# A change to a kernel

A Trainium2 kernel in raw Bass. Each change is traced through the code before it is run; then its result is given, and at the end why.

## The inputs

The reference program's inputs, by name, type and shape:

~~~text
x: float32 [16, 256, 256]
ctx_1024: float32 [16, 256, 256]
g_xattn: float32 [1]
g_ffn: float32 [1]
L0_xattn_w_q: float32 [256, 256]
L0_xattn_b_q: float32 [256]
L0_xattn_w_k: float32 [256, 256]
L0_xattn_b_k: float32 [256]
L0_xattn_w_v: float32 [256, 256]
L0_xattn_b_v: float32 [256]
L0_xattn_w_o: float32 [256, 256]
L0_xattn_b_o: float32 [256]
L0_ffn_conf_w: float32 [8, 256]
L0_ffn_conf_b: float32 [8]
L0_ffn_gate_w: float32 [8, 1024, 256]
L0_ffn_up_w: float32 [8, 1024, 256]
L0_ffn_down_w: float32 [8, 256, 1024]
L0_ffn_wealth: float32 [8]
~~~

## The kernel

This version passes the check below. Parts that the changes do not touch are left out, as marked.

~~~python
import concourse.bass as bass
from concourse import mybir
from contextlib import ExitStack
BATCHES, SEQ, D = 16, 256, 256
HEADS, DK = 16, 16
EXPERTS, INNER = 8, 1024
P = 128
TOKENS = BATCHES * SEQ
HC = D // P
QT = SEQ // P
SLOT = 32
GROUPS = HEADS * SLOT // P
HPG = P // SLOT
STACK = 64
HPP = P // STACK
HPAIRS = HEADS // HPP
SHIFT = 3 * DK
# ... lines 18 to 26 left out
BLOCKS = P // DK // HPP
# ... lines 28 to 30 left out
WCOLS = 3 * HC * INNER
EPS = 1e-5
FAR = -3.0e38
fp32 = mybir.dt.float32
# ... lines 35 to 39 left out
def build_program(nc, x, ctxT, wq, wk, wv, wo, bq, bk, bv, bo, confT, conf_b, wealth, g_attn, g_ffn,
                  gate_T, up_T, down_T, ident, tri, expert_row, expert_no, token_no, ones_at, pick_rows, pad_rows, out):
    disp = nc.dram_tensor("dispatched", [EXPERTS * REGION, ROW], fp32, kind="Internal").ap()
    with ExitStack() as keep:
        def sb(stack, name, shape, dt=fp32):
            return stack.enter_context(nc.sbuf_tensor(name, shape, dt))
        def sem(name):
            return keep.enter_context(nc.semaphore(name))
# ... lines 48 to 51 left out
        tiles = sb(keep, "tiles", [P, EXPERTS], i32)
# ... lines 53 to 60 left out
        attention_stage(nc, sb, sem, load_third, stage, disp, out, x, ctxT, wq, wk, wv, wo,
                        bq, bk, bv, bo, confT, conf_b, wealth, g_attn, g_ffn, ident, tri,
                        expert_row, expert_no, token_no, ones_at, pick_rows, pad_rows, idn, pads, s_padded, counts, tiles)
        expert_stage(nc, sb, sem, load_third, disp, out, idn, tiles, stage, s_stage, s_hi, s_split, s_padded)
class Alone:
    def __init__(self, eng, name, seen):
        self.eng, self.seen, self.register = eng, seen, eng.alloc_register(name)
    def wait_ge(self, semaphore, value):
        if not isinstance(value, int):
            self.eng.reg_mov(self.register, value)
            value = self.register
        self.eng.wait_ge(*self.seen)
        self.eng.wait_ge(semaphore, value)
def attention_stage(nc, sb_in, sem, load_third, stage, disp, out, x, ctxT, wq, wk, wv, wo,
                    bq, bk, bv, bo, confT, conf_b, wealth, g_attn, g_ffn, ident, tri,
                    expert_row, expert_no, token_no, ones_at, pick_rows, pad_rows, idn, pads, s_padded, counts, tiles):
    with ExitStack() as own:
        def sb(name, shape, dt=fp32):
            return sb_in(own, name, shape, dt)
        x_all = sb("x_all", [P, BATCHES, QT, D])
        cT = [sb(f"ctxT{i}", [P, HC, SEQ]) for i in range(2)]
        wq_s = sb("wq_s", [P, HC, D])
        wk_s = sb("wk_s", [P, HC, D])
        wv_s = sb("wv_s", [P, HC, D])
        wo_s = sb("wo_s", [P, HC, D])
        bq_s = sb("bq_s", [P, HC])
        bk_s = sb("bk_s", [P, HC])
        bv_s = sb("bv_s", [P, D])
        bo_s = sb("bo_s", [P, D])
        conf_s = sb("conf_s", [P, HC, EXPERTS])
        cb_s = sb("cb_s", [P, QT, EXPERTS])
        wealth_s = sb("wealth_s", [P, QT, EXPERTS])
        eoff = sb("eoff", [P, QT, EXPERTS])
        eno = sb("eno", [P, QT, EXPERTS])
        tok = sb("tok", [P, BATCHES * QT], i32)
        tri_s = sb("tri_s", [P, P])
        before = sb("before", [P, P], f32r)
        ones = sb("ones", [P, P], f32r)
        gates = sb("gates", [P, 2])
        tg = sb("tg", [P, 2])
        minus_half = sb("minus_half", [P, QT])
        stats = sb("stats", [P, QT, 6])
        mv = sb("mv", [P, QT, 2])
        rstd = sb("rstd", [P, QT])
        shift = sb("shift", [P, QT])
        stats2 = sb("stats2", [P, QT, 6])
        mv2 = sb("mv2", [P, QT, 2])
        rstd2 = sb("rstd2", [P, QT])
        shift2 = sb("shift2", [P, QT])
        xn = sb("xn", [P, QT, D])
        xT = sb("xT", [P, HC, SEQ])
        dense = {what: sb(f"{what}_dense", [P, HC, SEQ]) for what in "QK"}
        high = {what: sb(f"{what}_high", [P, HC, SEQ], f32r) for what in "QK"}
# ... lines 114 to 120 stand in the diff
        v = [sb(f"values{i}", [P, QT, HEADS, SLOT]) for i in range(2)]
        probs = [sb(f"probs{i}", [P, HPG, QT, SEQ]) for i in range(2)]
        oS = sb("oS", [P, GROUPS, SEQ])
        rsum = sb("rsum", [P, QT, HEADS])
        on = sb("on", [P, QT, D])
        oT = sb("oT", [P, HC, SEQ])
        row = [sb(f"row{i}", [P, QT, ROW]) for i in range(2)]
        x2T = sb("x2T", [P, HC, SEQ])
        z = sb("z", [P, QT, EXPERTS])
        ez = sb("ez", [P, QT, EXPERTS])
        bids = sb("bids", [P, QT, EXPERTS])
        t8 = sb("t8", [P, QT, EXPERTS])
        u8 = sb("u8", [P, QT, EXPERTS])
        bqs = sb("bqs", [P, HC])
        m1 = sb("m1", [P, QT, EXPERTS])
        m2 = sb("m2", [P, QT, EXPERTS])
        m12 = sb("m12", [P, QT, EXPERTS], f32r)
        macc = sb("macc", [P, EXPERTS], f32r)
        v1 = sb("v1", [P, QT])
        v2 = sb("v2", [P, QT])
        r1 = sb("r1", [P, QT])
        dv = sb("dv", [P, QT])
        ed = sb("ed", [P, QT])
        w1 = sb("w1", [P, QT])
        s8 = sb("s8", [P, QT, EXPERTS])
        sum2 = sb("sum2", [P, QT])
        c8 = sb("c8", [P, QT, EXPERTS])
        w2 = sb("w2", [P, QT])
        posf = sb("posf", [P, 2, QT])
        posi = sb("posi", [P, 2, QT], i32)
        scores = own.enter_context(nc.psum_tensor("scores", [P, HPP * QT, SEQ], fp32))
        maxps = own.enter_context(nc.psum_tensor("maxps", [P, 2, QT, SEQ], fp32))
        pv = own.enter_context(nc.psum_tensor("pv", [P, 512], fp32))
        misc = own.enter_context(nc.psum_tensor("misc", [P, MISC, 2, 256], fp32))
        names = """x_loaded x_rest_loaded ctx_loaded consts_loaded pads_loaded pads_stored consts_made constants_ready
            misc_written ln_stats ln_chain ln_scaled ln_done ln2_chain ln2_stats ln2_scaled
            ln2_done bias_added q_split k_split high_chain unit_written unit_read first_loaded picks_loaded picks_ready half_made shifted max_scored max_taken pv_done pv_read
            sums_inverted x2_stored sigmoid_half_ready route_chain masks_ready second_ready
            rows_chain rows_ready scattered count_chain counted values_made
            scale_chain scale2_chain""".split()
        s = {n: sem(n) for n in names}
        misc_read = [sem(f"misc_read{n}") for n in range(MISC)]
        AHEAD, NEXT, LATE = ["K", "TX", "Q"], ["V", "MT"], ["RK"]
        BACK = ["TO0", "TO1", "TN", "WO", "TX2", "LG"]
        FULL = ["V", "TO0", "TO1", "K", "TX", "TN", "WO", "RK", "Q", "TX2", "MT", "LG"]
        class Use:
            def __init__(self, order, before, rounds=None):
                self.order, self.before = order, before
                self.phase, self.rounds = (before % MISC, before // MISC) if rounds is None else (0, rounds)
            def place(self, what):
                n = self.phase + self.order.index(what)
                return n % MISC, self.rounds + n // MISC
# ... lines 173 to 197 left out
        PRO0 = Use(["TX", "K", "Q"], 0)
        PRO1 = Use(["V", "TX", "K", "Q", "MT"], after_all(PRO0))
        def without(*parts):
            return [n for n in FULL if not any(n in part for part in parts)]
# ... lines 202 to 204 left out
        assert before2 % MISC == 0 and len(FULL) % MISC == 0
        def full_use(b):
            rounds = len(FULL) // MISC
            return Use(FULL, b * len(FULL) + (before2 - 2 * len(FULL)), b * rounds + (before2 // MISC - 2 * rounds))
        ITER14 = Use(without(AHEAD), after_all(full_use(BATCHES - 3)))
        ITER15 = Use(without(AHEAD, NEXT), after_all(ITER14))
        EPILOGUE = Use(without(AHEAD, NEXT), after_all(ITER15))
        EPILOGUE2 = Use(LATE + ["COUNT"], after_all(EPILOGUE))
        def over_batches(eng, body):
            body(0, 0, ITER0, True, True, False, False)
            body(1, 1, ITER1, True, True, True, False)
            with eng.Fori(1, BATCHES // 2 - 1) as i:
                for b, par in ((i * 2, 0), (i * 2 + 1, 1)):
                    body(b, par, full_use(b), True, True, True, True)
            body(BATCHES - 2, 0, ITER14, False, True, True, True)
            body(BATCHES - 1, 1, ITER15, False, False, True, True)
        def of_batch(b, t):
            return x_all[:, bass.ds(b, 1), t, :].rearrange("p o d -> p (o d)")
        def is_first(b):
            return isinstance(b, int) and b == 0
        def chain(eng, name, each, b, behind=0, start=0):
            n = [start]
            def link(instruction):
                n[0] += 1
                assert n[0] <= each
                instruction.then_inc(s[name], 1)
                if n[0] - start > behind:
                    eng.wait_ge(s[name], b * each + n[0] - behind)
            return link
        def pad_experts(eng, experts):
            eng.wait_ge(s["pads_loaded"], 16)
            eng.wait_ge(s["counted"], 1)
            for e in experts:
                n = eng.value_load(counts[0:1, e:e + 1], min_val=0, max_val=TOKENS)
                eng.dma_start(disp[bass.ds(n + e * REGION, TILE)].rearrange("(t p) d -> p t d", p=P),
                              pads[:].unsqueeze(1).to_broadcast([P, TT, ROW])).then_inc(s_padded[min(e, 1)], 16)
        block = own.enter_context(nc.Block())
        @block.sync
        def _(sp):
            def load_x(b, loaded="x_loaded"):
                sp.dma_start(x_all[:, b], x[b].rearrange("(t p) d -> p t d", p=P)).then_inc(s[loaded], 16)
            def load(of_all, name):
                for to, of in of_all:
                    sp.dma_start(to, of).then_inc(s[name], 16)
            def load_ctx(b, par):
                if not is_first(b):
                    sp.wait_ge(s["ctx_loaded"], b * 16)
                sp.dma_start(cT[par][:], ctxT[bass.ds(b, 1)].rearrange("o (c p) s -> p (o c) s", p=P)).then_inc(s["ctx_loaded"], 16)
            load_x(0)
            first = ((idn[:], ident), (wk_s[:], wk.rearrange("(c p) n -> p c n", p=P)), (bk_s[:], bk),
                     (wq_s[:], wq.rearrange("(c p) n -> p c n", p=P)), (bq_s[:], bq), (ones_row[:], ones_at))
            assert len(first) == NFIRST
# ... lines 257 to 263 stand in the diff
            consts = ((wv_s[:], wv.rearrange("(c p) n -> p c n", p=P)), (bv_s[:], bv),
                      (gates[:, 0:1], g_attn), (gates[:, 1:2], g_ffn), (bo_s[:], bo),
                      (wo_s[:], wo.rearrange("(c p) n -> p c n", p=P)),
                      (conf_s[:], confT.rearrange("(c p) n -> p c n", p=P)), (cb_s[:], conf_b),
                      (wealth_s[:], wealth), (eoff[:], expert_row), (eno[:], expert_no),
                      (tri_s[:], tri), (tok[:], token_no))
            assert len(consts) == NCONST
            load(consts, "consts_loaded")
            load(((pads[:], pad_rows),), "pads_loaded")
            def store_shift(b, par, use):
                use.read(sp, "MT")
                for u in range(HPP):
                    row_ = u * STACK + SHIFT
                    sp.dma_start(q[par][row_:row_ + 1].bitcast(fp32), max_rows[u * HPAIRS:(u + 1) * HPAIRS].bitcast(fp32)).then_inc(s["shifted"], 16)
            for b in range(2, BATCHES):
                load_x(b, "x_rest_loaded")
            store_shift(0, 0, PRO1)
            sp.wait_ge(s["pads_loaded"], 16)
            sp.dma_start(out[TOKENS:], pads[:, 0:D]).then_inc(s["pads_stored"], 16)
            def store_residual(b, use):
                use.read(sp, "WO")
                sp.dma_start(out[bass.ds(b * SEQ, SEQ)].rearrange("(t p) d -> p t d", p=P),
                             x_all[:, bass.ds(b, 1)].rearrange("p o t d -> p (o t) d")).then_inc(s["x2_stored"], 16)
            def body(b, par, use, ahead, nxt, back, late):
                if ahead:
                    sp.wait_ge(s["misc_written"], use.before)
                    load_ctx(b + 2, par)
                if back:
                    store_residual(b - 1, use)
                if nxt:
                    store_shift(b + 1, 1 - par, use)
            over_batches(sp, body)
            store_residual(BATCHES - 1, EPILOGUE)
            pad_experts(sp, range(0, EXPERTS, 2))
            sp.wait_ge(s["x2_stored"], 16 * BATCHES)
            sp.wait_ge(s["pads_stored"], 16)
        @block.tensor
        def _(pe):
            mm = nc.tensor.matmul
            def turn(source, what, use):
                use.free(pe, what)
                for t in range(QT):
                    for c in range(HC):
                        last = nc.tensor.transpose(use.bank(what)[:, c, t * P:(t + 1) * P], source[:, t, c * P:(c + 1) * P], idn[:])
                last.then_inc(s["misc_written"], 1)
            def turn_x(b, use):
                pe.wait_ge(s["ln_done"], b * QT + QT)
                turn(xn, "TX", use)
            def project(weights, source, what, use):
                use.free(pe, what)
                for o in range(HC):
                    for c in range(HC):
                        last = mm(use.bank(what)[:, o, :], weights[:, c, o * P:(o + 1) * P], source[:, c, :], start=c == 0, stop=c == HC - 1)
                last.then_inc(s["misc_written"], 1)
            def project_q(use):
                use.read(pe, "TX")
                project(wq_s, xT, "Q", use)
            def project_k(b, par, use):
                pe.wait_ge(s["ctx_loaded"], b * 16 + 16)
                project(wk_s, cT[par], "K", use)
            def project_v(par, use):
                use.free(pe, "V")
                for t in range(QT):
                    for c in range(HC):
                        last = mm(use.bank("V")[:, t, :], cT[par][:, c, t * P:(t + 1) * P], wv_s[:, c, :], start=c == 0, stop=c == HC - 1)
                last.then_inc(s["misc_written"], 1)
            def write_unit(n):
                if not (isinstance(n, int) and n == 0):
                    pe.wait_ge(s["unit_read"], n)
            def stack(b, what, c, n):
# ... lines 334 to 342 stand in the diff
                    pe.wait_ge(s["unit_read"], units)
                if not (is_first(b) and pair == 0):
                    pe.wait_ge(s["max_taken"], b * HPAIRS + pair)
                for t in range(QT):
                    for u in range(HPP):
                        r = slice(u * STACK, u * STACK + SHIFT)
                        last = mm(maxps[:, u, t, :], q[par][r, pair, t * P:(t + 1) * P], k[par][r, pair, :], start=True, stop=True)
                last.then_inc(s["max_scored"], 1)
            def turn_maxima(b, use):
                pe.wait_ge(s["max_taken"], b * HPAIRS + HPAIRS)
                use.free(pe, "MT")
                for t in range(QT):
                    last = nc.tensor.transpose(use.bank("MT")[0:HEADS, 0, t * P:(t + 1) * P], max_neg[:, t, :], idn[:])
                last.then_inc(s["misc_written"], 1)
            def score(b, par, pair):
                if pair == 0:
                    pe.wait_ge(s["shifted"], b * (16 * HPP) + 16 * HPP)
                write_unit(unit(b, f"S{pair}"))
                for t in range(QT):
                    for u in range(HPP):
                        r = slice(u * STACK, (u + 1) * STACK)
                        last = mm(scores[:, u * QT + t, :], k[par][r, pair, t * P:(t + 1) * P], q[par][r, pair, :],
                                  start=True, stop=True)
                last.then_inc(s["unit_written"], 1)
            def weigh(b, par, g):
                pe.wait_ge(s["unit_read"], unit(b, f"S{2 * g + 1}") + 1)
                if not (is_first(b) and g == 0):
                    pe.wait_ge(s["pv_read"], b * GROUPS + g)
                for t in range(QT):
                    for j in range(HPG):
                        last = mm(pv[j * SLOT:(j + 1) * SLOT, 0:SEQ], v[par][:, t, g * HPG + j, :], probs[g % 2][:, j, t, :],
                                  start=t == 0, stop=t == QT - 1)
                last.then_inc(s["pv_done"], 1)
            def turn_heads(b, t, use):
                if t == 0:
                    pe.wait_ge(s["pv_read"], b * GROUPS + GROUPS)
                use.free(pe, f"TO{t}")
                for g in range(GROUPS):
                    last = nc.tensor.transpose(use.bank(f"TO{t}")[:, g // 2, (g % 2) * P:(g % 2 + 1) * P], oS[:, g, t * P:(t + 1) * P], idn[:])
                last.then_inc(s["misc_written"], 1)
            def turn_normed(use):
                use.read(pe, "TO1")
                turn(on, "TN", use)
            def attn_out(use):
                use.read(pe, "TN")
                use.free(pe, "WO")
                for t in range(QT):
                    for c in range(HC):
                        last = mm(use.bank("WO")[:, t, :], oT[:, c, t * P:(t + 1) * P], wo_s[:, c, :], start=c == 0, stop=c == HC - 1)
                last.then_inc(s["misc_written"], 1)
            def turn_x2(b, par, use):
                pe.wait_ge(s["ln2_done"], b * QT + QT)
                turn(row[par], "TX2", use)
            def logits(use):
                use.read(pe, "TX2")
                use.free(pe, "LG")
                for t in range(QT):
                    for c in range(HC):
                        last = mm(use.bank("LG")[:, t, 0:EXPERTS], x2T[:, c, t * P:(t + 1) * P], conf_s[:, c, :], start=c == 0, stop=c == HC - 1)
                last.then_inc(s["misc_written"], 1)
            def ranks(b, use):
                pe.wait_ge(s["masks_ready"], b + 1)
                use.free(pe, "RK")
                for t in range(QT):
                    mm(use.bank("RK")[:, t, 0:EXPERTS], before[:], m12[:, t, :], start=True, stop=False)
                    if t == 1:
                        mm(use.bank("RK")[:, t, 0:EXPERTS], ones[:], m12[:, 0, :], start=False, stop=False)
                    last = mm(use.bank("RK")[:, t, 0:EXPERTS], ones[:], macc[:], start=False, stop=True)
# ... lines 411 to 500 left out
            mm(EPILOGUE2.bank("COUNT")[:, 0, 0:EXPERTS], ones[:], macc[:], start=True, stop=True).then_inc(s["misc_written"], 1)
        @block.scalar
        def _(act):
            def exps(b, pair):
# ... lines 505 to 508 left out
                at = pair % 2 * HPP
                nc.scalar.activation(probs[g % 2][:, at:at + HPP].rearrange("p u t s -> p (u t) s"), scores[:],
                                     ACT.Exp).then_inc(s["unit_read"], 1)
            def read_stack(par, what, c, n):
                to, bias = (q, 0.0) if what == "Q" else (k, ones_row[:, 0:1])
                act.wait_ge(s["unit_written"], n + 1)
                nc.scalar.activation(to[par][:, c * BLOCKS:(c + 1) * BLOCKS, :], scores[:], ACT.Identity,
# ... lines 516 to 531 left out
            def read_dense(b, what, bias, scale, use):
                use.written(act, what)
                if not is_first(b):
                    act.wait_ge(s["q_split" if what == "Q" else "k_split"], b)
                for c in range(HC):
                    last = nc.scalar.activation(dense[what][:, c, :], use.bank(what)[:, c, :], ACT.Identity, bias=bias[:, c:c + 1], scale=scale)
                last.then_inc(use.freed(what), 1)
            def read_q(b, use):
                read_dense(b, "Q", bqs, DK ** -0.5, use)
            def read_k(b, use):
                read_dense(b, "K", bk_s, 1.0, use)
            def read_pv(b, g):
                act.wait_ge(s["pv_done"], b * GROUPS + (g + 1))
                nc.scalar.activation(oS[:, g, :], pv[:, 0:SEQ], ACT.Copy).then_inc(s["pv_read"], 1)
# ... lines 546 to 551 left out
            def high_part(b, what, use):
# ... lines 553 to 555 left out
                nc.scalar.activation(high[what][:], dense[what][:], ACT.Copy).then_inc(s["high_chain"], 1)
            act.wait_ge(s["first_loaded"], 16 * NFIRST)
            nc.scalar.activation(bqs[:], bq_s[:], ACT.Copy, scale=DK ** -0.5).then_inc(s["consts_made"], 1)
            act.wait_ge(s["consts_made"], 1)
            for b, use in ((0, PRO0), (1, PRO1)):
# ... lines 561 to 563 left out
                high_part(b, "K", use)
                read_q(b, use)
                high_part(b, "Q", use)
# ... lines 567 to 616 left out
        @block.vector
        def _(dve):
# ... lines 619 to 638 left out
            def norm_heads(b, t, use):
                use.written(dve, f"TO{t}")
                heads = use.bank(f"TO{t}")[:].rearrange("p a (h c) -> p (a h) c", c=SLOT)
                V.reciprocal(rsum[:, t, :], heads[:, :, DK]).then_inc(s["sums_inverted"], 1)
                dve.wait_ge(s["sums_inverted"], b * QT + (t + 1))
                V.tensor_tensor(on[:, t, :].rearrange("p (h d) -> p h d", d=DK), heads[:, :, 0:DK],
                                rsum[:, t, :].unsqueeze(2).to_broadcast([P, HEADS, DK]), ALU.mult).then_inc(use.freed(f"TO{t}"), 1)
# ... lines 646 to 660 left out
            def read_v(par, use):
                use.written(dve, "V")
                for t in range(QT):
                    last = V.tensor_tensor(v[par][:, t, :, 0:DK], use.bank("V")[:, t, :].rearrange("p (h d) -> p h d", d=DK),
                                           bv_s[:].rearrange("p (h d) -> p h d", d=DK), ALU.add)
                last.then_inc(use.freed("V"), 1)
            def maxima(b, pair):
                dve.wait_ge(s["max_scored"], b * HPAIRS + (pair + 1))
                to = max_neg[:].rearrange("p t (u n) -> p u t n", u=HPP)[:, :, :, pair]
                V.tensor_reduce(to, maxps[:], AX.X, ALU.max, negate=True).then_inc(s["max_taken"], 1)
            def read_maxima(b, use):
                use.written(dve, "MT")
                if not is_first(b):
                    dve.wait_ge(s["shifted"], b * (16 * HPP))
                V.tensor_copy(max_rows[:], use.bank("MT")[0:HEADS, 0, :]).then_inc(use.freed("MT"), 1)
            def read_logits(b, use):
                use.written(dve, "LG")
                V.tensor_tensor(z[:], use.bank("LG")[:, :, 0:EXPERTS], cb_s[:], ALU.add).then_inc(use.freed("LG"), 1)
            def first_choice(b):
                dve.wait_ge(s["sigmoid_half_ready"], b + 1)
                link = chain(dve, "route_chain", 14, b)
                link(V.tensor_scalar(t8[:], ez[:], 1.0, None, ALU.add))
                link(V.reciprocal(u8[:], t8[:]))
                link(V.tensor_tensor(bids[:], u8[:], wealth_s[:], ALU.mult))
                link(V.tensor_reduce(v1[:], bids[:], AX.X, ALU.max))
                link(V.tensor_tensor(t8[:], bids[:], spread(v1), ALU.is_equal))
                link(V.scalar_tensor_tensor(u8[:], t8[:], -float(EXPERTS), eno[:], ALU.mult, ALU.add))
                link(V.tensor_reduce(r1[:], u8[:], AX.X, ALU.min))
                link(V.tensor_tensor(m1[:], u8[:], spread(r1), ALU.is_equal))
            def second_choice(b):
                link = chain(dve, "route_chain", 14, b, start=8)
                link(V.scalar_tensor_tensor(bids[:], m1[:], FAR, bids[:], ALU.mult, ALU.add))
                link(V.tensor_reduce(v2[:], bids[:], AX.X, ALU.max))
                V.tensor_tensor(dv[:], v2[:], v1[:], ALU.subtract)
                link(V.tensor_tensor(t8[:], bids[:], spread(v2), ALU.is_equal))
                link(V.scalar_tensor_tensor(u8[:], t8[:], -float(EXPERTS), eno[:], ALU.mult, ALU.add))
                link(V.tensor_reduce(r1[:], u8[:], AX.X, ALU.min))
                link(V.tensor_tensor(m2[:], u8[:], spread(r1), ALU.is_equal))
                V.tensor_tensor(m12[:], m1[:], m2[:], ALU.add).then_inc(s["masks_ready"], 1)
            def positions(b, par, use):
                use.written(dve, "RK")
                if not is_first(b):
                    dve.wait_ge(s["scattered"], b * (16 * 2 * QT))
                V.tensor_tensor(u8[:], use.bank("RK")[:, :, 0:EXPERTS], eoff[:], ALU.add).then_inc(use.freed("RK"), 1)
                use.read(dve, "RK")
                dve.wait_ge(s["second_ready"], b + 1)
                link = chain(dve, "rows_chain", 14, b, behind=1)
                link(V.tensor_tensor(t8[:], m1[:], u8[:], ALU.mult))
                link(V.tensor_tensor(s8[:], m2[:], u8[:], ALU.mult))
                link(V.tensor_reduce(posf[:, 0, :], t8[:], AX.X, ALU.add))
                link(V.tensor_reduce(posf[:, 1, :], s8[:], AX.X, ALU.add))
                link(V.tensor_scalar(sum2[:], ed[:], 1.0, None, ALU.add))
                link(V.tensor_copy(posi[:], posf[:]))
                link(V.reciprocal(v1[:], sum2[:]))
                link(V.tensor_copy(row[par][:, :, TOKCOL:TOKCOL + 1].bitcast(i32),
                                   tok[:, bass.ds(b * QT, QT)].unsqueeze(2)))
                link(V.tensor_scalar(w1[:], v1[:], tg[:, 1:2], None, ALU.mult))
                link(V.tensor_tensor(macc[:], macc[:].bitcast(fp32), m12[:, 0, :].bitcast(fp32), ALU.add))
                link(V.tensor_tensor(w2[:], w1[:], ed[:], ALU.mult))
                link(V.tensor_tensor(macc[:], macc[:].bitcast(fp32), m12[:, 1, :].bitcast(fp32), ALU.add))
                link(V.tensor_tensor(t8[:], m1[:], spread(w1), ALU.mult))
                link(V.tensor_tensor(c8[:], m2[:], spread(w2), ALU.mult))
                dve.wait_ge(s["rows_chain"], b * 14 + 14)
                V.tensor_tensor(row[par][:, :, COMB:COMB + EXPERTS], t8[:], c8[:], ALU.add).then_inc(s["rows_ready"], 1)
            def rest_part(b, what):
                dve.wait_ge(s["high_chain"], b * 2 + (1 if what == "K" else 2))
                V.tensor_tensor(rest[what][:], dense[what][:], high[what][:].bitcast(fp32),
# ... lines 728 to 737 stand in the diff
            V.memset(v[1][:], 1.0)
            V.memset(macc[:].bitcast(fp32), 0.0)
            rest_part(0, "K")
            for rows in row:
                V.memset(rows[:, :, D:], 0.0)
            rest_part(0, "Q")
            V.memset(ones[:].bitcast(fp32), 1.0).then_inc(s["constants_ready"], 1)
            dve.wait_ge(s["constants_ready"], 1)
            dve.wait_ge(s["consts_loaded"], 16 * NCONST)
            dve.wait_ge(s["consts_made"], 2)
            V.tensor_copy(before[:], tri_s[:])
            read_v(0, PRO1)
            for pair in range(HPAIRS):
                maxima(0, pair)
                if pair == 1:
                    rest_part(1, "K")
                if pair == 2:
                    rest_part(1, "Q")
            read_maxima(0, PRO1)
            def body(b, par, use, ahead, nxt, back, late):
                def max_of_next(pair):
                    if nxt:
                        maxima(b + 1, pair)
                if ahead:
                    stats_x(b + 2)
                if nxt:
                    read_v(1 - par, use)
                max_of_next(0)
                if back:
                    norm_heads(b - 1, 0, use)
                max_of_next(1)
                if back:
                    norm_heads(b - 1, 1, use)
                max_of_next(2)
                if late:
                    first_choice(b - 2)
                max_of_next(3)
                if late:
                    second_choice(b - 2)
                if back:
                    residual(b - 1, use)
                max_of_next(4)
                if late:
                    positions(b - 2, par, use)
                max_of_next(5)
                max_of_next(6)
                max_of_next(7)
                if nxt:
                    read_maxima(b + 1, use)
                if back:
                    read_logits(b - 1, use)
            over_batches(dve, body)
# ... lines 790 to 806 left out
        @block.gpsimd
        def _(pool):
# ... lines 809 to 823 left out
            def split(b, what, use, units):
# ... lines 825 to 827 left out
                G.tensor_copy(high[what][:], dense[what][:]).then_inc(s["high_chain"], 1)
                alone.wait_ge(s["high_chain"], b * 2 + (1 if what == "K" else 2))
                G.tensor_tensor(rest[what][:], dense[what][:], high[what][:].bitcast(fp32),
                                ALU.subtract).then_inc(s["q_split" if what == "Q" else "k_split"], 1)
# ... lines 832 to 851 left out
            def body(b, par, use, ahead, nxt, back, late):
                if ahead:
                    scale_x(b + 2)
                    split(b + 2, "K", use, units_before(b) + (UNITS.index("K1") + 1 - len(UNITS)))
                if back:
                    scale_of(b - 1, "scale2_chain", "ln2_stats", mv2, rstd2, shift2, "ln2_scaled")
                if ahead:
                    split(b + 2, "Q", use, units_before(b))
# ... lines 860 to 868 left out
def expert_stage(nc, sb_in, sem, load_third, disp, out, idn, tiles, stage, s_stage, s_hi, s_split, s_padded):
    with ExitStack() as own:
        def sb(name, shape, dt=fp32):
            return sb_in(own, name, shape, dt)
# ... lines 873 to 876 left out
        x_hi = sb("x_hi", [P, HC, TILE], f32r)
        x_lo = sb("x_lo", [P, HC, TILE], f32r)
        x_full = sb("x_full", [P, HC, FIRST])
# ... lines 880 to 890 left out
        turned = own.enter_context(nc.psum_tensor("turned", [P, HC, TILE], fp32))
# ... lines 892 to 914 left out
        def part(n, half):
            start = n * third + half * (third // 2)
            return slice(start, start + third // 2)
        def weights(of, mat):
            return of[:, mat * third:(mat + 1) * third].rearrange("p (c n) -> p c n", c=IC if mat == 2 else HC)
        def wait_stage(eng, e, n):
            eng.wait_ge(s_stage[e % STAGES][n], 16 * (e // STAGES + 1))
        def over_tiles(eng, name, first, rest, before_rest=None):
            r = eng.alloc_register(name)
            eng.reg_mov(r, 0)
            for e in range(EXPERTS):
# ... lines 926 to 928 left out
                with eng.If(count > 0):
                    if before_rest:
                        before_rest(e)
                    with eng.Fori(0, count) as j:
                        done = eng.snap(r)
                        rest(e, j, done, done + (e + 1))
                        eng.reg_add(r, r, 1)
            return eng.snap(r)
        def over_tiles_hinted(eng, name, first, rest, before_rest):
# ... lines 938 to 940 left out
            for e in range(EXPERTS):
# ... lines 942 to 948 left out
                with nc.body(body, valid_engines=[eng.engine]):
                    before_rest(e)
                    with eng.Fori(0, count) as j:
                        done = eng.snap(r)
                        rest(e, j, done, done + (e + 1))
# ... lines 954 to 958 left out
        block = own.enter_context(nc.Block())
        @block.sync
        def _(sp):
# ... lines 962 to 969 left out
            def rest(e, j, r, n):
                sp.wait_ge(s_noted, n)
                load_rows(j * TILE + (e * REGION + FIRST))
            done = over_tiles(sp, "sp_count", first, rest)
            sp.wait_ge(s_noted, done + EXPERTS)
            load_rows(0)
        @block.tensor
        def _(pe):
            mm = nc.tensor.matmul
            def turn_rows(after_load):
                pe.wait_ge(s_rows, after_load)
                for t in range(TT):
                    for c in range(HC):
                        last = nc.tensor.transpose(turned[:, c, t * P:(t + 1) * P], xg[:, t, c * P:(c + 1) * P], idn[:])
                last.then_inc(s_turned, 1)
            def gate_up(pair, n):
                pe.wait_ge(s_made, n * PAIRS + (pair + 1))
                for mat, bank in ((0, gate[pair % 2]), (1, up[pair % 2])):
                    for i in range(2):
                        cols = slice((2 * pair + i) * P, (2 * pair + i + 1) * P)
                        terms = [(w, r, c) for w, r in ((hi, x_hi), (hi, x_lo), (lo, x_hi)) for c in range(HC)]
                        for m, (w, r, c) in enumerate(terms):
                            last = mm(bank[:, i, :], weights(w, mat)[:, c, cols], r[:, c, :],
                                      start=m == 0, stop=m == len(terms) - 1)
                last.then_inc(s_pair, 1)
            def contract(pair, r_before, n):
# ... lines 996 to 998 left out
                for i in (2 * pair, 2 * pair + 1):
                    for t in range(TT):
                        for m, (r, w) in enumerate(((h_hi, hi), (h_lo, hi), (h_hi, lo))):
                            last = mm(down[t][:, 0:D], r[:, i, t * P:(t + 1) * P], weights(w, 2)[:, i, :],
# ... lines 1003 to 1005 left out
            def rest(e, j, r, n):
# ... lines 1007 to 1019 left out
            def first_gate_up(e, half, n):
                pe.wait_ge(s_made, n * PAIRS + (half + 1))
                w = stages[e % STAGES]
                for mat, bank in ((0, gate[half]), (1, up[half])):
                    if half == 0:
                        wait_stage(pe, e, mat)
                    for c in range(HC):
                        last = mm(bank[:].rearrange("p a b -> p (a b)"), x_full[:, c, :],
                                  weights(w, mat)[:, c, half * (INNER // 2):(half + 1) * (INNER // 2)],
                                  start=c == 0, stop=c == HC - 1)
                last.then_inc(s_pair, 2)
            def flip_h(e, half, n):
                pe.wait_ge(s_made, n * PAIRS + (2 * half + 4))
                if 2 * e + half > 0:
                    pe.wait_ge(s_flipped, 2 * e + half)
                for i in range(IC // 2):
                    last = nc.tensor.transpose(flip[:, i, :], h[half][:].rearrange("p a b -> p (a b)")[:, i * P:(i + 1) * P], idn[:])
                last.then_inc(s_flip, 1)
            def first_contract(e, half, pieces):
                pe.wait_ge(s_flipped, 2 * e + half + 1)
                w = weights(stages[e % STAGES], 2)
                for i in pieces:
                    at = half * (IC // 2) + i
                    last = mm(down[0][:, 0:D], hT[half][:, i, :], w[:, at, :], start=at == 0, stop=at == IC - 1)
# ... lines 1044 to 1058 left out
            over_tiles_hinted(pe, "pe_count", first, rest, before_rest)
        @block.scalar
        def _(act):
# ... lines 1062 to 1065 left out
            def rest(e, j, r, n):
# ... lines 1067 to 1072 left out
            def first(e, r, n):
                def round_weights(*halves):
                    for m, half in halves:
                        wait_stage(act, e, m)
                        nc.scalar.activation(hi[:, part(m, half)], stages[e % STAGES][:, part(m, half)], ACT.Copy).then_inc(s_hi, 1)
                def first_silu(half):
                    act.wait_ge(s_pair, n * PAIRS + (2 * half + 2))
                    nc.scalar.activation(silu[half][:], gate[half][:], ACT.Silu).then_inc(s_silu, 2)
                def read_flip(half):
                    act.wait_ge(s_flip, 2 * e + half + 1)
                    nc.scalar.activation(hT[half][:], flip[:], ACT.Copy).then_inc(s_flipped, 1)
# ... lines 1084 to 1094 left out
            over_tiles(act, "act_count", first, rest)
        @block.vector
        def _(dve):
# ... lines 1098 to 1115 left out
            def rest(e, j, r, n):
# ... lines 1117 to 1127 left out
            def first(e, r, n):
                def rest_of_weights(*halves):
                    for m, half in halves:
                        dve.wait_ge(s_hi, len(HALVES) * e + HALVES.index((m, half)) + 1)
                        V.tensor_tensor(lo[:, part(m, half)], stages[e % STAGES][:, part(m, half)],
                                        hi[:, part(m, half)].bitcast(fp32), ALU.subtract).then_inc(s_split[m], 1)
                def first_h(half):
                    if e > 0:
                        dve.wait_ge(s_flipped, 2 * e)
                    dve.wait_ge(s_silu, n * PAIRS + (2 * half + 2))
                    V.tensor_tensor(h[half][:], silu[half][:], up[half][:], ALU.mult).then_inc(s_made, 2)
                note_rows(e)
                rest_of_weights(*HALVES[:2])
                first_h(0)
                rest_of_weights(*HALVES[2:4])
                first_h(1)
                rest_of_weights(*HALVES[4:])
                next_rows(r, n, e)
                V.tensor_scalar(y[:, 0, :], down[0][:, 0:D], weight[:, 0:1], None, ALU.mult).then_inc(s_y, TT)
            V.memset(note[:], 0.0).then_inc(s_made, 2)
            rest_of_rows(1)
            over_tiles(dve, "dve_count", first, rest)
        @block.gpsimd
        def _(pool):
            alone = Alone(pool, "pool_awaited2", (s_stage[0][0], 16))
            def wait_added(firsts, r, t=0):
                alone.wait_ge(s_added, r * (16 * TT) + 16 * (t + 1))
                if firsts > 1:
                    pool.wait_ge(s_first_added, 16 * (firsts - 1))
            def load_weights(e):
                for n in range(3):
                    load_third(pool, e, n, stages[e % STAGES])
            for e in range(1, STAGES):
                load_weights(e)
            def first(e, r, n):
                if 0 < e and e + STAGES - 1 < EXPERTS:
                    alone.wait_ge(s_down, n)
                    for m in range(3):
                        pool.wait_ge(s_split[m], 2 * e)
                    load_weights(e + STAGES - 1)
                pool.wait_ge(s_y, n * TT + TT)
                if e > 0:
                    wait_added(e, r)
                pool.indirect_dma_start(out, bass.IndirectOffsetOnAxis(token[:, 0:1], axis=0),
                                        y[:, 0, :], None, compute_op=ALU.add).then_inc(s_added if e == 0 else s_first_added, 16)
            def rest(e, j, r, n):
                for t in range(TT):
                    pool.wait_ge(s_y, n * TT + (t + 1))
                    wait_added(e + 1, r, t)
                    pool.indirect_dma_start(out, bass.IndirectOffsetOnAxis(token[:, t:t + 1], axis=0),
                                            y[:, t, :], None, compute_op=ALU.add).then_inc(s_added, 16)
            done = over_tiles(pool, "pool_count", first, rest)
            wait_added(EXPERTS, done)
def kernel(x, ctx_1024, g_xattn, g_ffn, L0_xattn_w_q, L0_xattn_b_q, L0_xattn_w_k, L0_xattn_b_k,
           L0_xattn_w_v, L0_xattn_b_v, L0_xattn_w_o, L0_xattn_b_o, L0_ffn_conf_w, L0_ffn_conf_b,
           L0_ffn_gate_w, L0_ffn_up_w, L0_ffn_down_w, L0_ffn_wealth):
    import numpy as np
    import concourse.bacc as bacc
    from concourse.bass_utils import run_bass_kernel_spmd
# ... lines 1187 to 1193 stand in the diff
        return np.ascontiguousarray(b.reshape(HEADS, DK)[heads].reshape(HC, P).T)
    def on_partitions(row, repeat=1):
        return np.ascontiguousarray(np.broadcast_to(np.tile(row.reshape(-1), repeat), (P, row.size * repeat)))
    def by_partition(w):
        e, rows, cols = w.shape
# ... lines 1199 to 1212 stand in the diff
    arrays = {
        "x": a(x),
        "ctxT": np.ascontiguousarray(a(ctx_1024).transpose(0, 2, 1)),
        "wq": head_columns(a(L0_xattn_w_q)),
        "wk": head_columns(a(L0_xattn_w_k)),
        "wv": np.ascontiguousarray(a(L0_xattn_w_v).T),
        "wo": np.ascontiguousarray(a(L0_xattn_w_o).T),
        "bq": head_rows(a(L0_xattn_b_q)),
        "bk": head_rows(a(L0_xattn_b_k)),
        "bv": on_partitions(a(L0_xattn_b_v)),
        "bo": on_partitions(a(L0_xattn_b_o)),
        "confT": np.ascontiguousarray(a(L0_ffn_conf_w).T),
        "conf_b": on_partitions(a(L0_ffn_conf_b), QT),
        "wealth": on_partitions(a(L0_ffn_wealth), QT),
        "g_attn": on_partitions(a(g_xattn)),
        "g_ffn": on_partitions(a(g_ffn)),
        "gate_T": by_partition(a(L0_ffn_gate_w)),
        "up_T": by_partition(a(L0_ffn_up_w)),
        "down_T": by_partition(a(L0_ffn_down_w)),
        "ident": np.eye(P, dtype=np.float32),
        "tri": np.triu(np.ones((P, P), np.float32), 1),
        "expert_row": on_partitions(experts * REGION, QT),
# ... lines 1235 to 1241 stand in the diff
    handles = {name: nc.dram_tensor(name, list(v.shape), mybir.dt.from_np(v.dtype), kind="ExternalInput").ap()
               for name, v in arrays.items()}
    out = nc.dram_tensor("out", [TOKENS + P, D], fp32, kind="ExternalOutput").ap()
    build_program(nc, out=out, **handles)
    result = run_bass_kernel_spmd(nc, [arrays], core_ids=[0])
    return result.results[0]["out"][:TOKENS].reshape(BATCHES, SEQ, D)
~~~

## The check

Each version is built for the chip and then run in the instruction-level simulator with its race detector on. The run must end, and the outputs must be finite and agree with the reference within bounds. A version can fail by a data race, a semaphore race, a deadlock, NaN or inf, wrong values, a read of memory that it has not written, or a refusal by the build. The simulator fills memory that was never written with NaN and refuses most reads of bytes that still belong to an earlier tile.

## Change 1, to the kernel above

~~~diff
--- before.py
+++ after.py
@@ -114,7 +114,8 @@
         rest = {what: sb(f"{what}_rest", [P, HC, SEQ], f32r) for what in "QK"}
         q = [sb(f"queries{i}", [P, HPAIRS, SEQ], f32r) for i in range(2)]
         k = [sb(f"keys{i}", [P, HPAIRS, SEQ], f32r) for i in range(2)]
-        picks = {what: sb(f"picks_{what}", [P, BLOCKS, P], f32r) for what in ("Q high", "Q rest", "K high", "K rest")}
+        picks = {what: sb(f"picks_{what}", [P, P], f32r) for what in ("Q high", "Q rest", "K high", "K rest")}
+        picks_in = sb("picks_in", [P, 4, P])
         ones_row = sb("ones_row", [P, 1])
         max_neg = sb("max_neg", [P, QT, HEADS])
         max_rows = sb("max_rows", [HEADS, SEQ], f32r)
@@ -257,7 +258,7 @@
             load(first[:1], "first_loaded")
             load_ctx(0, 0)
             load(first[1:], "first_loaded")
-            load(((probs[0][:], pick_rows),), "picks_loaded")
+            load(((picks_in[:], pick_rows),), "picks_loaded")
             load_ctx(1, 1)
             sp.wait_ge(s["x_loaded"], 16)
             load_x(1)
@@ -334,9 +335,12 @@
                 if c == 0:
                     pe.wait_ge(s["q_split" if what == "Q" else "k_split"], b + 1)
                 write_unit(n)
-                for i in range(BLOCKS):
-                    mm(scores[:, i, :], picks[what + " high"][:, i, :], high[what][:, c, :], start=True, stop=False)
-                    last = mm(scores[:, i, :], picks[what + " rest"][:, i, :], rest[what][:, c, :], start=False, stop=True)
+                for i in (0, 1):
+                    for part, source in (("high", high), ("rest", rest)):
+                        for block in (i, i + HPP):
+                            r = slice(block * HPP * DK, (block + 1) * HPP * DK)
+                            last = mm(scores[:, block, :], picks[f"{what} {part}"][r, :], source[what][r, c, :],
+                                      start=part == "high", stop=part == "rest")
                 last.then_inc(s["unit_written"], 1)
             def max_scores(b, par, pair, units):
                 if pair == 0:
@@ -728,10 +732,9 @@
                                 ALU.subtract).then_inc(s["q_split" if what == "Q" else "k_split"], 1)
             stats_x(0)
             dve.wait_ge(s["picks_loaded"], 16)
-            loaded = probs[0][:].rearrange("p m t (h c) -> p m (t h) c", c=P)
             for n, what in enumerate("QK"):
                 for m, part in enumerate(("high", "rest")):
-                    last = V.tensor_copy(picks[f"{what} {part}"][:], loaded[:, 2 * n + m])
+                    last = V.tensor_copy(picks[f"{what} {part}"][:], picks_in[:, 2 * n + m])
             last.then_inc(s["picks_ready"], 1)
             stats_x(1)
             V.memset(v[0][:], 1.0)
@@ -1187,7 +1190,7 @@
     def a(value):
         return np.asarray(value)
     blocks = P // DK
-    heads = [HPP * (blocks // HPP * c + i % (blocks // HPP)) + i // (blocks // HPP) for c in range(HC) for i in range(blocks)]
+    heads = [blocks * c + i for c in range(HC) for i in range(blocks)]
     def head_columns(w):
         return np.ascontiguousarray(w.reshape(HEADS, DK, D)[heads].reshape(D, D).T)
     def head_rows(b):
@@ -1199,14 +1202,14 @@
         return np.ascontiguousarray(w.transpose(0, 2, 1).reshape(e, cols // P, P, rows).transpose(0, 2, 1, 3).reshape(e, P, -1))
     pad_rows = np.zeros((P, ROW), np.float32)
     pad_rows[:, TOKCOL] = np.arange(TOKENS, TOKENS + P, dtype=np.int32).view(np.float32)
-    pick_rows = np.zeros((P, 2, 2, BLOCKS, P), np.float32)
+    pick_rows = np.zeros((P, 2, 2, P), np.float32)
     for n, terms in enumerate((((0, 2), (1,)), ((0, 1), (2,)))):
         for part in range(2):
             for i in range(BLOCKS):
                 for u in range(HPP):
                     for term in terms[part]:
                         for dim in range(DK):
-                            pick_rows[DK * (BLOCKS * u + i) + dim, n, part, i, STACK * u + DK * term + dim] = 1
+                            pick_rows[DK * (HPP * i + u) + dim, n, part, STACK * u + DK * term + dim] = 1
     ones_at = np.zeros((P, 1), np.float32)
     ones_at[SHIFT::STACK] = 1
     experts = np.arange(EXPERTS, dtype=np.float32)
@@ -1235,7 +1238,7 @@
         "expert_no": on_partitions(experts, QT),
         "token_no": np.ascontiguousarray(np.arange(TOKENS, dtype=np.int32).reshape(-1, P).T),
         "ones_at": ones_at,
-        "pick_rows": pick_rows.reshape(P, HPG, QT, SEQ),
+        "pick_rows": pick_rows.reshape(P, 4, P),
         "pad_rows": pad_rows,
     }
     nc = bacc.Bacc("TRN2", target_bir_lowering=False, num_devices=1)
~~~

### Trace

1. Diff inventory.
   - SBUF: each `picks` tile goes from [P, BLOCKS, P] to [P, P]. `picks_in` [P, 4, P] fp32 is new.
   - sync: the `pick_rows` load goes to `picks_in` instead of `probs[0]`, still on `picks_loaded`.
   - tensor, `stack`: 128-row matmuls over four blocks become 32-row matmuls, in a new order. PSUM tensor `scores`, semaphore `unit_written`.
   - vector: the copies read `picks_in[:, 2 * n + m]`. `picks_ready` is unchanged.
   - host: `heads`, the `pick_rows` shape and row index, and the final reshape change.

2. Space and shapes. The old picks took 4·4·128·4 = 8192 bytes a partition. The new ones take 4·512 + 2048 = 4096, so space shrinks. The host array is (P, 2, 2, P) reshaped to (P, 4, P). Index 2n+m selects (what, part), as the DVE loop does, and each copy is [P, P] to [P, P].

3. Who writes `picks_in` before it is read? The sync DMA writes all 128 partitions and all 512 words. DVE keeps `dve.wait_ge(s["picks_loaded"], 16)`, and one DMA adds 16, so 16 means fully landed. The copies then write all four `picks` tiles, and the last one increments `picks_ready`. The consumer's wait on it is in the omitted lines before `if c == 0`, or elsewhere on PE, and that part of the protocol is not altered.

4. Does `probs[0]` lose an initial write that someone needs? `exps` writes `probs[g % 2][:, at:at + HPP]` with at = 0 for even pairs and 2 for odd ones. `weigh` waits for `unit(b, f"S{2 * g + 1}") + 1`, so all four planes exist before the read. Dropping the staging use leaves nothing unwritten.

5. Head order. The old list for j = 4u+i gives 2·(4c+i)+u. The new list gives head 8c+j at block j. The new pick row is 16·(2i+u)+dim, so block position 2i+u holds head 8c+2i+u. It goes to output row 64u+16·term+dim, in slot c·4+i. Old and new both put head 2·pair+u in stack u of pair c·4+i. Trips: c=0, i=0, u=1 gives head 1; c=1, i=3, u=1 gives head 15. `head_columns` and `head_rows` use the same list, so weights and biases agree.

6. Row slices. `r = slice(block * HPP * DK, ...)` steps by 32: 0:32, 32:64, 64:96, 96:128. Heads 2·block and 2·block+1 occupy exactly those rows of `high` and `rest`. The one-hot rows for i = block lie at 32i+16u+dim, inside the slice. Rows outside it hold other blocks' heads in the new order, so values match. Stationary and moving operands start on the same partition at 0/32/64/96, the starts the Trainium skill's TensorE page allows for row tiles. The output is partitions 0 to 127 and 256 fp32 columns, half a bank.

7. Accumulation bits. `scores` is [P, 4, 256] fp32, or 4096 bytes: blocks 0 and 1 share its first bank, blocks 2 and 3 its second. The issue order per `stack` is:
   - i=0: high 0, high 2, rest 0, rest 2
   - i=1: high 1, high 3, rest 1, rest 3

   Would the start of block 1 clear block 0's bits mid-group? Block 0's rest is issued earlier, and matmuls start and complete in program order, so group 0 is closed. Blocks 3 and 2 behave the same way. Each pair's groups sit in different banks. In issue order the accumulation is right.

8. Bank use across row tiles. The old matmuls used all 128 rows, so consecutive ones occupied the same rows. Now each block is its own row tile: block 0 rows 0-31, block 1 rows 32-63, block 2 rows 64-95, block 3 rows 96-127. The inner pair (0, 2) writes different banks, so that overlap is legal. What about the seam from i=0 to i=1? The sequence there is:
   - rest 0: row tile 0, first bank
   - rest 2: row tile 64, second bank
   - high 1: row tile 32, first bank
   - high 3: row tile 96, second bank

   No semaphore stands between these, and only the last matmul of the unit increments one.

9. Can rest 0 and high 1 be in flight together? The Trainium skill's TensorE page has matmuls on distinct row groups running concurrently, with starts about 4 ns apart. High 1 uses rows 32-63, idle since the unit began, and its weight load does not conflict with row groups 0 or 64. A 256-column stream lasts at least 256/2.4 = 107 ns. High 1 can begin a few ns after rest 2, which begins a few ns after rest 0. Rest 0 still writes the first bank across all four quadrants, and high 1 writes the same bank and quadrants at other columns. Rest 2 and high 3 do the same in the second bank.

10. Does completion in program order save this? It orders bytes and bits, but not simultaneous bank access. The skill's PSUM page states that two TensorE writes from different row tiles of one tiling mode into one bank and quadrant raise `PSUM_COLLISION`, and that software must keep them apart. The other split-row users satisfy this: `max_scores` writes `maxps[:, u, t, :]`, where u is one 2 KiB bank per row tile, and `score` writes `scores[:, u * QT + t, :]`, bank u for row tile u. Only the new `stack` puts two row tiles in one bank without a wait.

11. Neighbours. The entry to `stack` passes `write_unit(n)`, which waits for earlier readers of `scores`. The exit increments `unit_written` on rest 3, after which the ACT reader waits for n+1. In-order completion covers the earlier seven matmuls. These seams hold, and no semaphore count changed, so no deadlock arises.

12. Weighing. Data layout, initialisation, counts and accumulation order all close. The remaining fault is the unordered same-bank write by row tiles 0 and 32 (and 64 and 96), first met in the very first `stack` call. The forecast is a PSUM bank conflict, with the reservation that a checker looking only at bytes and queue order would let it through.

Verdict before the run: it fails with a data race (chance of passing: 36 in 100).

### Result

The version failed with a data race.

~~~text
PsumBankConflict: PSUM bank conflict (core 0): PE WRITE(scores) and the earlier PE WRITE(scores) both use PSUM bank 0, partitions 0-31, and nothing orders them: the earlier instruction is PE instruction #15 and engine PE is only synchronized with PE instructions through #8. PSUM collision: two Tensor Engine matmuls from different row tiles (stationary operands at SBUF partitions 0 and 32, tiling mode 32x128) write the same PSUM bank quadrant (partitions 0-127 and 0-127) without ordering. The PE array runs different row tiles of one tiling mode concurrently; on trn2 this is NRT error 1004 (PSUM_COLLISION) at 4 or more fp32 columns per matmul and silently wrong sums at 1-2 columns.
Prior Instruction I-294 :  PE Matmult out=[dt.float32@scores_set:[[1024, 128], [1, 256]]] in=[dt.float32r@K_rest_set:[[512, 32], [1, 256]], dt.float32r@picks_K rest_set:[[128, 32], [1, 128]]] start_tensor_calc=False stop_tensor_calc=True tile_size=(32, 128) tile_position=(0, 0) 
Current Instruction I-296 :  PE Matmult out=[dt.float32@scores_set+256:[[1024, 128], [1, 256]]] in=[dt.float32r@K_high_set+16384:[[512, 32], [1, 256]], dt.float32r@picks_K high_set+4096:[[128, 32], [1, 128]]] start_tensor_calc=True stop_tensor_calc=False tile_size=(32, 128) tile_position=(32, 0) 
~~~

## Trying a fix

Steps 8 to 10 found this fault: I-294 is rest 0 at tile_position (0, 0), and I-296 is high 1 at (32, 0), writing `scores` +256 in the same bank 0. One row tile per bank, here 64 rows, supplies the missing order through the queue.

~~~diff
--- before.py
+++ after.py
@@ -115,6 +115,6 @@
         q = [sb(f"queries{i}", [P, HPAIRS, SEQ], f32r) for i in range(2)]
         k = [sb(f"keys{i}", [P, HPAIRS, SEQ], f32r) for i in range(2)]
-        picks = {what: sb(f"picks_{what}", [P, P], f32r) for what in ("Q high", "Q rest", "K high", "K rest")}
-        picks_in = sb("picks_in", [P, 4, P])
+        picks = {what: sb(f"picks_{what}", [P, HPP, P], f32r) for what in ("Q high", "Q rest", "K high", "K rest")}
+        picks_in = sb("picks_in", [P, 4, HPP, P])
         ones_row = sb("ones_row", [P, 1])
         max_neg = sb("max_neg", [P, QT, HEADS])
@@ -339,6 +339,6 @@
                     for part, source in (("high", high), ("rest", rest)):
                         for block in (i, i + HPP):
-                            r = slice(block * HPP * DK, (block + 1) * HPP * DK)
-                            last = mm(scores[:, block, :], picks[f"{what} {part}"][r, :], source[what][r, c, :],
+                            r = slice(block // HPP * STACK, (block // HPP + 1) * STACK)
+                            last = mm(scores[:, block, :], picks[f"{what} {part}"][r, i, :], source[what][r, c, :],
                                       start=part == "high", stop=part == "rest")
                 last.then_inc(s["unit_written"], 1)
@@ -1203,5 +1203,5 @@
     pad_rows = np.zeros((P, ROW), np.float32)
     pad_rows[:, TOKCOL] = np.arange(TOKENS, TOKENS + P, dtype=np.int32).view(np.float32)
-    pick_rows = np.zeros((P, 2, 2, P), np.float32)
+    pick_rows = np.zeros((P, 2, 2, HPP, P), np.float32)
     for n, terms in enumerate((((0, 2), (1,)), ((0, 1), (2,)))):
         for part in range(2):
@@ -1210,5 +1210,5 @@
                     for term in terms[part]:
                         for dim in range(DK):
-                            pick_rows[DK * (HPP * i + u) + dim, n, part, STACK * u + DK * term + dim] = 1
+                            pick_rows[DK * (HPP * i + u) + dim, n, part, i % HPP, STACK * u + DK * term + dim] = 1
     ones_at = np.zeros((P, 1), np.float32)
     ones_at[SHIFT::STACK] = 1
@@ -1239,5 +1239,5 @@
         "token_no": np.ascontiguousarray(np.arange(TOKENS, dtype=np.int32).reshape(-1, P).T),
         "ones_at": ones_at,
-        "pick_rows": pick_rows.reshape(P, 4, P),
+        "pick_rows": pick_rows.reshape(P, 4, HPP, P),
         "pad_rows": pad_rows,
     }
~~~

Rows 0-63 now write only the first bank and rows 64-127 only the second, as in `score`. Each pick plane is zero on the other block's 32 rows, so sums are unchanged. The `picks` tiles and `picks_in` total 8192 bytes a partition, which the old picks also took. Waits and increments stay. The remaining risk is a value or readiness fault hidden behind the conflict, which the printed lines do not suggest. Chance of passing: 90 in 100.

The patched version passed the check.

The run confirms that the 64-row split clears the conflict and that the outputs agree; the patched version was not run on a chip. It is a cure: each bank in `stack` now takes one row tile, with no added wait. It gives up the 32-row tiles, four row tiles becoming two, and the space saving: `picks` and `picks_in` total 8192 bytes a partition again. The head order and separate staging stay.

## Why change 1 failed

The deciding rule is on the Trainium skill's PSUM page: software must keep different row tiles from writing one bank quadrant at the same time, even on disjoint columns. Before the change, each `stack` matmul used all 128 rows, a single row tile, so queue order was enough. A chip would be harmed too: error 1004 at 4 or more columns, and here there are 256. The failing version was not run on a chip.

The trace in hindsight. Steps 8 to 10 decided it. Step 3 left the consumer's wait on `picks_ready` to omitted lines. Step 12's reservation about a checker that looks only at bytes and queue order is settled: this one tracks row tiles. The similar pair in the second bank, blocks 2 and 3, is not named by the message; the patched version removes it too. Step 2's saving, 8192 to 4096 bytes a partition, holds for the failing version only.

To carry over. When a matmul over all 128 rows is cut into partition slices, map each slice's row tile to its PSUM bank across the whole issue sequence, loop seams included. Two different row tiles of one tiling mode that write one bank quadrant, even on disjoint columns, must be kept from writing at the same time, for example by a wait between them or by a bank for each.
